# Attention context normalisation split between the Vector engine and GpSimd, with its own ready semaphore and a spread-out schedule

A Trainium2 kernel in raw Bass, reviewed for correctness before it was run.

## The reference

~~~python
import numpy as np
import jax
import jax.numpy as jnp
def _softmax(x, axis=-1):
    return jax.nn.softmax(x, axis=axis)
def _gelu(x):
    return jax.nn.gelu(x, approximate=True)
def _silu(x):
    return jax.nn.silu(x)
def _sigmoid(x):
    return jax.nn.sigmoid(x)
def _layernorm(x, axis=-1, eps=1e-05):
    m = jnp.mean(x, axis=axis, keepdims=True)
    v = jnp.var(x, axis=axis, keepdims=True)
    return (x - m) / jnp.sqrt(v + eps)
def _scatter_add(tgt, idx, src, axis=0):
    return tgt.at[idx].add(src)
def _segment_sum(src, seg, n):
    return jax.ops.segment_sum(src, seg, n)
kernel_name = 'mk_adaln_d1_jaxref_r4_297c4b'
def setup_inputs(seed: int=0):
    np.random.seed(seed)
    _w = jnp.asarray
    def _L0_attn_setup():
        import jax, jax.numpy as jnp
        import numpy as np
        H = 256
        NH = 16
        HD = H // NH
        EPS = 1e-05
        def _attn_block(x, ln_gamma, ln_beta, W_qkv, b_qkv, W_out, b_out):
            B, S, _ = x.shape
            mu = jnp.mean(x, axis=-1, keepdims=True)
            var = jnp.mean(jnp.square(x - mu), axis=-1, keepdims=True)
            xn = (x - mu) / jnp.sqrt(var + EPS) * ln_gamma + ln_beta
            qkv = jnp.einsum('bsh,oh->bso', xn, W_qkv) + b_qkv
            qkv = qkv.reshape(B, S, 3, NH, HD).transpose(2, 0, 3, 1, 4)
            q, k, v = (qkv[0], qkv[1], qkv[2])
            scores = jnp.einsum('bhqd,bhkd->bhqk', q, k) / jnp.sqrt(jnp.asarray(HD, x.dtype))
            probs = jax.nn.softmax(scores, axis=-1)
            ctx = jnp.einsum('bhqk,bhkd->bhqd', probs, v)
            ctx = ctx.transpose(0, 2, 1, 3).reshape(B, S, H)
            out = jnp.einsum('bsh,oh->bso', ctx, W_out) + b_out
            return x + out
        key = jax.random.key(seed)
        ks = jax.random.split(key, 5)
        b_qkv = float(np.sqrt(6.0 / (H + 3 * H)))
        b_out = float(np.sqrt(6.0 / (H + H)))
        return {'hidden_states': jax.random.normal(ks[0], (2, 512, H), dtype=jnp.float32), 'ln_gamma': jnp.ones((H,), jnp.float32), 'ln_beta': jnp.zeros((H,), jnp.float32), 'W_qkv': jax.random.uniform(ks[1], (3 * H, H), jnp.float32, -b_qkv, b_qkv), 'b_qkv': jnp.zeros((3 * H,), jnp.float32), 'W_out': jax.random.uniform(ks[2], (H, H), jnp.float32, -b_out, b_out), 'b_out': jnp.zeros((H,), jnp.float32)}
    _L0_attn_in = _L0_attn_setup()
    def _L0_ffn_setup():
        import jax, jax.numpy as jnp
        import numpy as np
        B, S, D, O, E, K = (2, 512, 256, 256, 8, 2)
        key = jax.random.key(seed)
        ks = jax.random.split(key, 6)
        def w(k, shape, fan_in):
            return jax.random.normal(k, shape, jnp.float32) * fan_in ** (-0.5)
        return {'x': jax.random.normal(ks[0], (B, S, D), jnp.float32), 'gate_w': w(ks[1], (E, D), D), 'gate_b': jnp.zeros((E,), jnp.float32), 'w1': w(ks[2], (E, D, O), D), 'b1': jnp.zeros((E, O), jnp.float32), 'w2': w(ks[3], (E, O, O), O), 'b2': jnp.zeros((E, O), jnp.float32), 'w3': w(ks[4], (E, O, O), O), 'b3': jnp.zeros((E, O), jnp.float32)}
    _L0_ffn_in = _L0_ffn_setup()
    _L0_c = _w((lambda *s: np.random.randn(*s).astype(np.float32) * 0.05)(2, 256))
    _L0_wmod = _w((lambda *s: np.random.randn(*s).astype(np.float32) * 0.05)(256, 6 * 256) * 256 ** (-0.5))
    _d = {'L0_attn_hidden_states': _L0_attn_in['hidden_states'], 'L0_attn_ln_gamma': _L0_attn_in['ln_gamma'], 'L0_attn_ln_beta': _L0_attn_in['ln_beta'], 'L0_attn_W_qkv': _L0_attn_in['W_qkv'], 'L0_attn_b_qkv': _L0_attn_in['b_qkv'], 'L0_attn_W_out': _L0_attn_in['W_out'], 'L0_attn_b_out': _L0_attn_in['b_out'], 'L0_ffn_gate_w': _L0_ffn_in['gate_w'], 'L0_ffn_gate_b': _L0_ffn_in['gate_b'], 'L0_ffn_w1': _L0_ffn_in['w1'], 'L0_ffn_b1': _L0_ffn_in['b1'], 'L0_ffn_w2': _L0_ffn_in['w2'], 'L0_ffn_b2': _L0_ffn_in['b2'], 'L0_ffn_w3': _L0_ffn_in['w3'], 'L0_ffn_b3': _L0_ffn_in['b3'], 'L0_c': _L0_c, 'L0_wmod': _L0_wmod}
    _x0 = _d['L0_attn_hidden_states']
    _d['L0_attn_hidden_states'] = jax.random.normal(jax.random.fold_in(jax.random.key(seed), 1), (2, 2048, 256), dtype=_x0.dtype)
    del _x0
    return _d
def reference(L0_attn_hidden_states, L0_attn_ln_gamma, L0_attn_ln_beta, L0_attn_W_qkv, L0_attn_b_qkv, L0_attn_W_out, L0_attn_b_out, L0_ffn_gate_w, L0_ffn_gate_b, L0_ffn_w1, L0_ffn_b1, L0_ffn_w2, L0_ffn_b2, L0_ffn_w3, L0_ffn_b3, L0_c, L0_wmod):
    def _L0_attn_ref(hidden_states, ln_gamma, ln_beta, W_qkv, b_qkv, W_out, b_out):
        import jax, jax.numpy as jnp
        import numpy as np
        H = 256
        NH = 16
        HD = H // NH
        EPS = 1e-05
        def _attn_block(x, ln_gamma, ln_beta, W_qkv, b_qkv, W_out, b_out):
            B, S, _ = x.shape
            mu = jnp.mean(x, axis=-1, keepdims=True)
            var = jnp.mean(jnp.square(x - mu), axis=-1, keepdims=True)
            xn = (x - mu) / jnp.sqrt(var + EPS) * ln_gamma + ln_beta
            qkv = jnp.einsum('bsh,oh->bso', xn, W_qkv) + b_qkv
            qkv = qkv.reshape(B, S, 3, NH, HD).transpose(2, 0, 3, 1, 4)
            q, k, v = (qkv[0], qkv[1], qkv[2])
            scores = jnp.einsum('bhqd,bhkd->bhqk', q, k) / jnp.sqrt(jnp.asarray(HD, x.dtype))
            probs = jax.nn.softmax(scores, axis=-1)
            ctx = jnp.einsum('bhqk,bhkd->bhqd', probs, v)
            ctx = ctx.transpose(0, 2, 1, 3).reshape(B, S, H)
            out = jnp.einsum('bsh,oh->bso', ctx, W_out) + b_out
            return x + out
        return _attn_block(hidden_states, ln_gamma, ln_beta, W_qkv, b_qkv, W_out, b_out)
    def _L0_ffn_ref(x, gate_w, gate_b, w1, b1, w2, b2, w3, b3):
        import jax, jax.numpy as jnp
        import numpy as np
        B, S, D, O, E, K = (2, 512, 256, 256, 8, 2)
        probs = jax.nn.softmax(x @ gate_w.T + gate_b, axis=-1)
        _, topi = jax.lax.top_k(probs, K)
        onehot = jax.nn.one_hot(topi, E, dtype=probs.dtype)
        cw = jnp.einsum('bske,bsk->bse', onehot, probs[..., :K])
        out = jnp.zeros(x.shape[:2] + (O,), x.dtype)
        for e in range(E):
            h = jax.nn.relu(x @ w1[e] + b1[e])
            h = jax.nn.relu(h @ w2[e] + b2[e])
            h = h @ w3[e] + b3[e]
            out = out + cw[..., e:e + 1] * h
        return out
    x = L0_attn_hidden_states
    mod = (_silu(L0_c) @ L0_wmod).reshape(L0_c.shape[0], 6, 1, -1)
    sa, ca, ga, sb, cb, gb = (mod[:, 0], mod[:, 1], mod[:, 2], mod[:, 3], mod[:, 4], mod[:, 5])
    ga = (2 * (ga >= 0) - 1) * jnp.maximum(jnp.abs(ga), 0.25)
    gb = (2 * (gb >= 0) - 1) * jnp.maximum(jnp.abs(gb), 0.25)
    h = _layernorm(x, axis=-1) * (1 + ca) + sa
    x = x + ga * _L0_attn_ref(h, L0_attn_ln_gamma, L0_attn_ln_beta, L0_attn_W_qkv, L0_attn_b_qkv, L0_attn_W_out, L0_attn_b_out)
    h = _layernorm(x, axis=-1) * (1 + cb) + sb
    x = x + gb * _L0_ffn_ref(h, L0_ffn_gate_w, L0_ffn_gate_b, L0_ffn_w1, L0_ffn_b1, L0_ffn_w2, L0_ffn_b2, L0_ffn_w3, L0_ffn_b3)
    return x
_drawn_inputs = setup_inputs
def setup_inputs(seed=0):
    import zlib
    import numpy as np
    out = dict(_drawn_inputs(seed))
    spreads = {'L0_attn_ln_gamma': (1.0, 0.6),
     'L0_attn_ln_beta': (0.0, 0.413),
     'L0_attn_b_qkv': (0.0, 0.34),
     'L0_attn_b_out': (0.0, 0.34),
     'L0_ffn_gate_b': (0.0, 0.688),
     'L0_ffn_b1': (0.0, 2.0),
     'L0_ffn_b2': (0.0, 2.0),
     'L0_ffn_b3': (0.0, 0.8)}
    factors = {'L0_ffn_w1': 2.73}
    for name, (base, spread) in spreads.items():
        noise = np.random.default_rng([zlib.crc32(name.encode()), seed]).standard_normal(out[name].shape)
        drawn = base * np.exp(spread * noise) if base else spread * noise
        out[name] = jnp.asarray(drawn.astype(out[name].dtype))
    for name, factor in factors.items():
        out[name] = (out[name] * factor).astype(out[name].dtype)
    return out
~~~

## The kernel before

This version passed the check below.

Parts that the change does not touch are left out, as marked.

~~~python
import concourse.bass as bass
from concourse import mybir
from contextlib import ExitStack
P = 128
B, S, H = 2, 2048, 256
HEADS, HD = 16, 16
EXPERTS = 8
EPS = 1e-5
FLOOR = 0.25
KC = H // P
CHUNK = 512
CHUNKS = S // CHUNK
TILES = CHUNK // P
STILES = S // P
HEADROWS = B * HEADS
PARTS = 3
TERMS = 6
TROWS = TERMS * HD
HEAD_DMAS = 2 * TERMS
VW = 32
C_COND, C_BQK, C_LNG, C_LNB = 0, 4, 8, 10
C_EB = 12
C_IOTA = 44
NCOLS = 52
R_BV, R_BO, R_GB = 0, H, 2 * H
NROWS = 2 * H + EXPERTS
SA, CA, GA, SB_, CB, GB = range(6)
M_CA, M_SA, M_GA, M_GB = range(4)
def build(nc, x, cols, rows, wmod, wqkv_t, wout_t, gate_t, w1, w2, w3, b3, ident, ident_b, out):
    f32, f32r, bf16, u32 = mybir.dt.float32, mybir.dt.float32r, mybir.dt.bfloat16, mybir.dt.uint32
    ALU, ACT, AX = mybir.AluOpType, mybir.ActivationFunctionType, mybir.AxisListType
    ds = bass.ds
    ctx = ExitStack()
    def sb(name, shape, dt=f32):
        return ctx.enter_context(nc.sbuf_tensor(name, shape, dt))
    def sem(name):
        return ctx.enter_context(nc.semaphore(name))
    with ctx:
        q_parts = nc.dram_tensor("q_parts", [PARTS, HEADROWS * HD, S], bf16, kind="Internal").ap()
        k_parts = nc.dram_tensor("k_parts", [PARTS, HEADROWS * HD, S], bf16, kind="Internal").ap()
# ... lines 41 to 74 left out
        free_at_first = piece(3)
        ctx_sum = [piece(TILES * (HD + 1)).rearrange("p (t n) -> p t n", t=TILES) for _ in range(2)]
        rec = [piece(4) for _ in range(B)]
        logits = sb("logits", [P, B, STILES, EXPERTS])
        mparts = [sb(f"mparts{n}", [P, PARTS, TILES], bf16) for n in range(2)]
# ... lines 80 to 82 left out
        def sb_early(name, shape, dt=f32):
            return early.enter_context(nc.sbuf_tensor(name, shape, dt))
        vall = sb_early("vall", [P, HEADROWS * STILES * HD])
        pall = sb_early("pall", [P, STILES * CHUNK])
        q6 = sb_early("q6", [P, 2, S], bf16)
# ... lines 88 to 93 left out
        def sb_late(name, shape, dt=f32):
            return late.enter_context(nc.sbuf_tensor(name, shape, dt))
# ... lines 96 to 99 left out
        with nc.sbuf_tensor("call", [P, HEADROWS * STILES * HD], f32) as call:
# ... lines 101 to 103 left out
        late.close()
        v_heads = vall[:, :].rearrange("p (g t d) -> p g t d", t=STILES, d=HD)
        ctx_q = call[:, :].rearrange("p (n d) -> p n d", d=HD)
        ctx_h = call[:, :].rearrange("p (b h t d) -> p b h t d", b=B, h=HEADS, d=HD)
        s1 = call[:, :].rearrange("p (u b n) -> p u b n", u=4, b=B)
        h_tile = s1[:, 0].rearrange("p b (t f) -> p b t f", f=H)
# ... lines 110 to 130 left out
        ps = ctx.enter_context(nc.psum_tensor("ps", [P, 8, CHUNK], f32))
        MISC, ACC = 7, 6
        RING = [u % 3 for u in range(15)] + [1]
        BACK = [4, 2, 4] + [3] * 12 + [2]
        SCORE, ST = 0, 3
# ... lines 136 to 141 left out
        wmod_in = sem("wmod_in")
        sig_done = sem("sig_done")
        cond_done = sem("cond_done")
        mod_mm = sem("mod_mm")
        mod_done = sem("mod_done")
        fixed_done = sem("fixed_done")
        dve_step = sem("dve_step")
        pool_step = sem("pool_step")
        var_ready = sem("var_ready")
        std_ready = sem("std_ready")
        ln1_done = sem("ln1_done")
        h_ready = sem("h_ready")
        xr_step = sem("xr_step")
        xr_done = sem("xr_done")
        rest_ready = sem("rest_ready")
        y_ready = sem("y_ready")
        xt_mm = sem("xt_mm")
        xn_ready = sem("xn_ready")
        qk_mm = sem("qk_mm")
        v_mm = sem("v_mm")
        part1_ready = sem("part1_ready")
        parts_ready = sem("parts_ready")
        v_ready = sem("v_ready")
        parts_out = [sem(f"parts_out{b}") for b in range(B)]
        head_in = [sem(f"head_in{s}") for s in range(2)]
        v_staged = sem("v_staged")
        scores_mm = sem("scores_mm")
        max_done = sem("max_done")
        top_done = sem("top_done")
        m_parts = sem("m_parts")
        mt_mm = sem("mt_mm")
        mt_copied = sem("mt_copied")
        m_in = [sem(f"m_in{s}") for s in range(2)]
        st_mm = sem("st_mm")
        exp_done = sem("exp_done")
        pv_mm = sem("pv_mm")
        acc_out = sem("acc_out")
        ctx_mm = sem("ctx_mm")
        ctx_read = sem("ctx_read")
        ctx_done = sem("ctx_done")
        c_copied = sem("c_copied")
        ct_mm = sem("ct_mm")
        ct_ready = sem("ct_ready")
        proj_mm = sem("proj_mm")
        proj_read = sem("proj_read")
        z_ready = sem("z_ready")
        ht_mm = sem("ht_mm")
        ht_ready = sem("ht_ready")
        gate_mm = sem("gate_mm")
        gl_read = sem("gl_read")
        logits_less = sem("logits_less")
        gate_exp = sem("gate_exp")
        cw_done = sem("cw_done")
        cwt_mm = sem("cwt_mm")
        cwt_ready = sem("cwt_ready")
        b3_mm = sem("b3_mm")
        acc_init = sem("acc_init")
        ht_low = sem("ht_low")
        raw_in = sem("raw_in")
        w_step = sem("w_step")
        w_split = sem("w_split")
        h_mm = sem("h_mm")
        relu_out = sem("relu_out")
        low_out = sem("low_out")
        l3_mm = sem("l3_mm")
        l3_out = sem("l3_out")
        o_out = [sem(f"o_out{b}") for b in range(B)]
        CONSTS = 7 * 16
        STEPS = HEADROWS * CHUNKS
        QUADS = STILES // 4
        OPS = 4 * TILES
        FLAT = EXPERTS * CHUNKS
        def wait_apart(eng, semaphore, value):
            eng.wait_ge(semaphore, value)
            eng.nop(nofuse=True)
        def on_two(ap, n):
            return ap.unsqueeze(1).to_broadcast([P, n, ap.shape[1]])
        block = ctx.enter_context(nc.Block())
        @block.sync
        def _(sp):
            sp.dma_start(cs[:, :], cols).then_inc(cols_in, 16)
            xv = x.rearrange("b (t p) f -> p b t f", p=P)
            for c in range(CHUNKS):
                for b in range(B):
                    t = ds(c * TILES, TILES)
                    sp.dma_start(xs[:, b, t, :], xv[:, b, t, :]).then_inc(x_in[c > 0], 16)
                if c == 0:
# ... lines 229 to 236 left out
            with sp.Fori(0, CHUNKS) as c:
                for b in range(B):
                    sp.wait_ge(parts_ready, c * (4 * B) + 4 * (b + 1))
                    for o in range(4):
                        row = (b * KC + o % KC) * P
                        dst = (q_parts, k_parts)[o // KC][:, row:row + P, ds(c * CHUNK, CHUNK)]
                        sp.dma_start(dst.rearrange("r p s -> p r s"), parts[:, b, o]).then_inc(parts_out[b], 16)
            def load_head(g, s):
                for term, (qr, kr) in enumerate(((0, 0), (0, 1), (0, 2), (1, 0), (1, 1), (2, 0))):
                    for dst, src, r in ((q6, q_parts, qr), (k6, k_parts, kr)):
                        sp.dma_start(dst[term * HD:(term + 1) * HD, s, :],
                                     src[r, ds(g * HD, HD), :]).then_inc(head_in[s], 16)
            def load_m(n, par, s, c):
                sp.wait_ge(mt_copied, n + 1)
                for r in range(PARTS):
                    sp.dma_start(q6[TROWS + r:TROWS + r + 1, s, c * CHUNK:(c + 1) * CHUNK],
                                 mrows[par][r * TILES:(r + 1) * TILES, :]).then_inc(m_in[par], 16)
            for b in range(B):
                sp.wait_ge(parts_out[b], 16 * 4 * CHUNKS)
# ... lines 256 to 280 left out
            for c in range(CHUNKS):
                for b in range(B):
                    sp.wait_ge(l3_out, 4 * (FLAT - CHUNKS + c + 1) + 2 * (b + 1))
                    t = ds(c * TILES, TILES)
                    sp.dma_start(ov[:, b, t, :], xs[:, b, t, :]).then_inc(o_out[b], 16)
            for b in range(B):
                sp.wait_ge(o_out[b], 16 * CHUNKS)
        @block.tensor
        def _(pe):
# ... lines 290 to 337 left out
            def scores(n, s, c, u):
                t, kb = u // 4, u % 4
                if not (isinstance(n, int) and n == 0 and u < 3):
                    pe.wait_ge(max_done, n * OPS + (u - BACK[u] + 1))
                q0 = c * CHUNK + t * P
                mm(ps[:, SCORE + RING[u], :], q6[0:TROWS, s, q0:q0 + P],
                   k6[0:TROWS, s, kb * CHUNK:(kb + 1) * CHUNK], start=True, stop=True).then_inc(scores_mm, 1)
            def m_transpose(n, par):
                pe.wait_ge(m_parts, n + 1)
                nc.tensor.transpose(mt_ps, mparts[par][:, :, :].rearrange("p r t -> p (r t)"),
                                    idb[:, :]).then_inc(mt_mm, 1)
            def pv(n, s, q):
                pe.wait_ge(exp_done, n * STILES + 4 * (q + 1))
                if q == 0 and not (isinstance(n, int) and n == 0):
                    pe.wait_ge(acc_out, n)
                for j in range(4):
# ... lines 354 to 356 left out
                last.then_inc(pv_mm, 1)
            def ctx_out(n, par):
                pe.wait_ge(acc_out, n + 1)
                for t in range(TILES):
# ... lines 361 to 413 left out
            pv(STEPS - 1, 1, QUADS - 1)
            pe.wait_ge(ctx_read, STEPS - 1)
            ctx_out(STEPS - 1, 1)
            def front(c, first):
# ... lines 418 to 516 left out
        def _(act):
# ... lines 518 to 556 left out
            pair(CHUNKS - 1, False, True)
            def acc_copy(n, par):
                act.wait_ge(pv_mm, (n + 1) * QUADS)
                nc.scalar.activation(acc_sb[:, par, :], acc_ps, ACT.Copy).then_inc(acc_out, 1)
            def m_copy(n, par, fresh, in_place):
                if not fresh:
                    act.wait_ge(m_in[par], in_place)
                act.wait_ge(mt_mm, n + 1)
                nc.scalar.activation(mrows[par][:, :], mt_ps, ACT.Copy).then_inc(mt_copied, 1)
            def steps(i, first, last):
                for s in range(2):
                    for c in range(CHUNKS):
                        n = i * (2 * CHUNKS) + (s * CHUNKS + c)
                        step0 = first and s == 0 and c == 0
                        for k in range(STILES):
# ... lines 572 to 574 left out
                            nc.scalar.activation(prob[:, k, :], ps[:, ST + RING[k], :], ACT.Exp,
                                                 scale=HD ** -0.5).then_inc(exp_done, 1)
                            if k == 4 and not step0:
                                if not (first and s == 0 and c < 3):
# ... lines 579 to 590 left out
            steps(HEADROWS // 2 - 1, False, True)
            act.wait_ge(ctx_mm, STEPS - 2)
            acc_copy(STEPS - 1, 1)
            act.wait_ge(ctx_done, STEPS)
            def front(c):
                for b in range(B):
                    if not (isinstance(c, int) and c == 0):
                        wait_apart(act, ct_mm, (c - 1) * B + (b + 1))
                    nc.scalar.activation(c_tile[b].rearrange("p t (h d) -> p h t d", d=HD),
                                         ctx_h[:, b, :, ds(c * TILES, TILES), :], ACT.Copy).then_inc(c_copied, 1)
                for b in range(B):
                    act.wait_ge(ct_mm, c * B + (b + 1))
# ... lines 603 to 607 left out
            def back(c):
# ... lines 609 to 611 left out
                for b in range(B):
                    wait_apart(act, ht_mm, c * B + (b + 1))
                    for k in range(KC):
                        args = dict(bias=modc[:, 0, k, b:b + 1], scale=modc[:, 1, k, b:b + 1])
                        nc.scalar.activation(ht_h[:, k, b, ds(c * CHUNK, CHUNK)], ps[:, 6 + k, :],
                                             ACT.Identity, **args)
                        nc.scalar.activation(hc_t[b][:, k, :], ps[:, 6 + k, :], ACT.Identity,
# ... lines 619 to 647 left out
        def _(dve):
            v = nc.vector
            count = [0]
            def step(ins):
                ins.then_inc(dve_step, 1)
                count[0] += 1
                dve.wait_ge(dve_step, count[0])
            v.memset(vs[:, :, :, :], 0.0).then_inc(dve_step, 1)
            v.memset(k6[96:128, :, :], 1.0)
            dve.wait_ge(dve_step, 1)
            count[0] = 1
            v.memset(vs[:, :, :, HD:HD + 1], 1.0).then_inc(fixed_done, 1)
            dve.wait_ge(cols_in, 16)
            dve.wait_ge(sig_done, 1)
            step(v.tensor_scalar(mneg, sig, 1.0, None, ALU.add))
            step(v.reciprocal(mres, mneg))
            step(v.tensor_tensor(silu, mres, cs[:, C_COND:C_COND + 4], ALU.mult))
            for k in range(KC):
                v.tensor_copy(cond_b[:, k], silu[:, k * B:(k + 1) * B].unsqueeze(2).to_broadcast([P, B, P])
                              ).then_inc(cond_done, 1)
            LN = 7
            def normalise(src, b, at, nth):
                for t in range(TILES):
                    last = v.bn_stats(stats[b][:, t, :], src(t))
                last.then_inc(dve_step, 1)
                wait_apart(dve, dve_step, at + 1)
                for t in range(TILES):
                    last = v.bn_aggr(mv[b][:, t, :], stats[b][:, t, :])
                last.then_inc(dve_step, 1)
                dve.wait_ge(dve_step, at + 2)
                v.tensor_scalar(var[b], mv[b][:, :, 1], EPS, None, ALU.add).then_inc(var_ready, 1)
                dve.wait_ge(std_ready, nth + 1)
                v.reciprocal(rstd[b], std[b]).then_inc(dve_step, 1)
                dve.wait_ge(dve_step, at + 3)
                v.tensor_tensor(std[b], rstd[b], rstd[b], ALU.mult).then_inc(dve_step, 1)
                dve.wait_ge(dve_step, at + 4)
                v.tensor_tensor(std[b], std[b], var[b], ALU.mult).then_inc(dve_step, 1)
                dve.wait_ge(dve_step, at + 5)
                v.tensor_scalar(std[b], std[b], -0.5, 1.5, ALU.mult, ALU.add).then_inc(dve_step, 1)
                dve.wait_ge(dve_step, at + 6)
                v.tensor_tensor(rstd[b], rstd[b], std[b], ALU.mult).then_inc(dve_step, 1)
                dve.wait_ge(dve_step, at + 7)
            def centred(dst, src, b, t):
                return v.tensor_scalar(dst, src, mv[b][:, t, 0:1], rstd[b][:, t:t + 1], ALU.subtract, ALU.mult)
            def x_tile(b, t):
                return xs[:, b, ds(t, 1), :].rearrange("p t f -> p (t f)")
            def first_norm(c, b, at):
                normalise(lambda t: x_tile(b, c * TILES + t), b, at, c * (2 * B) + b)
                v.tensor_copy(mean1[:, b, ds(c * TILES, TILES)], mv[b][:, :, 0])
                v.tensor_copy(rstd1[:, b, ds(c * TILES, TILES)], rstd[b])
                for t in range(TILES):
                    last = centred(h_tile[:, b, t, :], x_tile(b, c * TILES + t), b, t)
# ... lines 700 to 706 left out
            def split(c, b, at):
                for o in range(4):
                    dve.wait_ge(rest_ready, c * (4 * B) + (4 * b + o + 1))
                    v.tensor_copy(parts[:, b, o, 1, :], rest[:, o % 2, :]).then_inc(dve_step, 1)
                    dve.wait_ge(dve_step, at + o + 1)
                    v.tensor_tensor(parts[:, b, o, 2, :], rest[:, o % 2, :], parts[:, b, o, 1, :],
                                    ALU.subtract).then_inc(parts_ready, 1)
                for u in range(2):
                    dve.wait_ge(v_mm, c * (2 * B) + (2 * b + u + 1))
                    v.tensor_tensor(
                        v_heads[:, b * HEADS:(b + 1) * HEADS, ds(c * TILES + 2 * u, 2), :].rearrange(
                            "p h t d -> p t h d"),
                        ps[:, 6 + u, :].rearrange("p (t h d) -> p t h d", t=2, d=HD),
                        on_two(rs[:, R_BV:R_BV + H], 2).rearrange("p t (h d) -> p t h d", d=HD),
                        ALU.add).then_inc(v_ready, 1)
            NORMS, SPLITS = 2 * B * LN, B * 4
# ... lines 723 to 733 left out
            dve.wait_ge(x_in[0], 16 * B)
            base = count[0]
            for b in range(B):
                first_norm(0, b, base + b * LN)
            count[0] = base + B * LN
            dve.wait_ge(mod_mm, 1)
            dve.wait_ge(const_in, CONSTS)
            for b in range(B):
                def blk(i):
                    return ps[:, 3 * b + i // 2, (i % 2) * H:(i % 2 + 1) * H]
                v.tensor_scalar(mod[:, b, M_CA], blk(CA), 1.0, None, ALU.add)
                v.tensor_copy(mod[:, b, M_SA], blk(SA))
                for m, i in ((M_GA, GA), (M_GB, GB)):
                    v.tensor_scalar(gtmp[:, 0], blk(i), 0.0, 2.0, ALU.is_ge, ALU.mult)
                    step(v.tensor_scalar(gtmp[:, 1], blk(i), -1.0, FLOOR, ALU.mult, ALU.max))
                    step(v.tensor_tensor(gtmp[:, 1], blk(i), gtmp[:, 1], ALU.max))
                    step(v.scalar_tensor_tensor(mod[:, b, m], gtmp[:, 0], -1.0, gtmp[:, 1], ALU.add, ALU.mult))
                v.tensor_tensor(gah[:, b, 0], mod[:, b, M_GA], mod[:, b, M_CA], ALU.mult)
                step(v.tensor_tensor(gtmp[:, 0], mod[:, b, M_SA], rs[:, R_BO:R_BO + H], ALU.add))
                step(v.tensor_tensor(gah[:, b, 1], gtmp[:, 0], mod[:, b, M_GA], ALU.mult))
                v.tensor_tensor(b3g[:, b], b3s[:, :], mod[0:EXPERTS, b, M_GB], ALU.mult)
            cview = ps[:, 6, 0:2 * KC * B].rearrange("p (m k b) -> p m k b", m=2, k=KC)
            v.tensor_copy(modc[:, 0], cview[:, 0])
            v.tensor_scalar(modc[:, 1], cview[:, 1], 1.0, None, ALU.add).then_inc(mod_done, 1)
            dve.wait_ge(mod_done, 1)
            dve.wait_ge(x_in[1], 16 * B * (CHUNKS - 1))
            base = count[0]
            for b in range(B):
                second_norm(0, b, base + b * LN)
            base += B * LN
            with dve.Fori(0, CHUNKS - 1) as c:
                pair(c, c * (NORMS + SPLITS) + base, False)
            base += (NORMS + SPLITS) * (CHUNKS - 1)
            pair(CHUNKS - 1, base, True)
            base += SPLITS
            def maximum(n, par, o):
                dve.wait_ge(scores_mm, n * OPS + (o + 1))
                if o == 0 and not (isinstance(n, int) and n < 2):
                    dve.wait_ge(top_done, n - 1)
                v.tensor_reduce(mx[par][:, o // 4, o % 4:o % 4 + 1], ps[:, SCORE + RING[o], :],
                                AX.X, ALU.max).then_inc(max_done, 1)
            def top(n, par, fresh):
                dve.wait_ge(max_done, (n + 1) * OPS)
                if not fresh:
                    dve.wait_ge(m_parts, n - 1)
                v.tensor_reduce(mtop[par], mx[par], AX.X, ALU.max).then_inc(top_done, 1)
            def context(n, at, par):
                dve.wait_ge(ctx_mm, n + 1)
                v.tensor_reduce(ctx_sum[par], ctx_ps[:, :, :, 0:HD + 1].rearrange("p t g n -> p t n g"),
                                AX.X, ALU.add).then_inc(ctx_read, 1)
                dve.wait_ge(ctx_read, n + 1)
                v.reciprocal(rec[par], ctx_sum[par][:, :, HD]).then_inc(dve_step, 1)
                dve.wait_ge(dve_step, at + 1)
                v.tensor_tensor(ctx_q[:, ds(n * TILES, TILES), :], ctx_sum[par][:, :, 0:HD],
                                rec[par].unsqueeze(2).to_broadcast([P, TILES, HD]),
                                ALU.mult).then_inc(ctx_done, 1)
            def steps(i, first, last):
                for s in range(2):
                    for c in range(CHUNKS):
                        n = i * (2 * CHUNKS) + (s * CHUNKS + c)
                        for o in range(OPS):
                            if not (last and s == 1 and c >= 2):
                                maximum(n + 2, c % 2, o)
                            if o == 1 and not (last and s == 1 and c == CHUNKS - 1):
                                top(n + 1, (c + 1) % 2, first and s == 0 and c == 0)
                            if o == 3 and not (first and s == 0 and c < 2):
                                context(n - 2, n + (base - 2), c % 2)
            for n in range(2):
                for o in range(OPS):
                    maximum(n, n, o)
                if n == 0:
                    top(0, 0, True)
            steps(0, True, False)
            with dve.Fori(1, HEADROWS // 2 - 1) as i:
                steps(i, False, False)
            steps(HEADROWS // 2 - 1, False, True)
            for n in (STEPS - 2, STEPS - 1):
                context(n, n + base, n % 2)
            base += STEPS
            def proj_add(c, b, at):
                dve.wait_ge(proj_mm, c * B + (b + 1))
                for u in range(2):
                    last = v.tensor_tensor(z_tile[b][:, 2 * u:2 * u + 2, :],
                                           ps[:, 2 + 2 * b + u, :].rearrange("p (t f) -> p t f", f=H),
                                           on_two(mod[:, b, M_GA], 2), ALU.mult)
                last.then_inc(proj_read, 1)
                dve.wait_ge(proj_read, c * B + (b + 1))
                xt = xs[:, b, ds(c * TILES, TILES), :]
                v.tensor_tensor(xt, xt, z_tile[b], ALU.add).then_inc(dve_step, 1)
                wait_apart(dve, dve_step, at + 1)
                normalise(lambda t: x_tile(b, c * TILES + t), b, at + 1, c * B + (2 * B * CHUNKS + b))
                for t in range(TILES):
                    last = centred(z_tile[b][:, t, :], x_tile(b, c * TILES + t), b, t)
                last.then_inc(z_ready, 1)
            per = B * (1 + LN)
            dve.wait_ge(xr_done, HEADROWS // 2)
            with dve.Fori(0, CHUNKS) as c:
                for b in range(B):
                    proj_add(c, b, c * per + (base + b * (1 + LN)))
                for b in range(B):
                    for k in range(KC):
                        dve.wait_ge(ht_ready, c * (B * KC) + (b * KC + k + 1))
                        t = ds(c * CHUNK, CHUNK)
                        v.tensor_tensor(ht_l[:, k, b, t], hc_t[b][:, k, :], ht_h[:, k, b, t].bitcast(f32),
                                        ALU.subtract).then_inc(ht_low, 1)
                for b in range(B):
                    dve.wait_ge(gate_mm, c * B + (b + 1))
                    v.tensor_tensor(logits[:, b, ds(c * TILES, TILES), :],
                                    ps[:, b, 0:TILES * EXPERTS].rearrange("p (t e) -> p t e", e=EXPERTS),
                                    on_two(rs[:, R_GB:R_GB + EXPERTS], TILES), ALU.add).then_inc(gl_read, 1)
            base += per * CHUNKS
            count[0] = base
            NT = B * STILES
            wide = [P, NT, EXPERTS]
            def over(a):
                return a.unsqueeze(2).to_broadcast(wide)
            iota = on_two(cs[:, C_IOTA:C_IOTA + EXPERTS], NT)
            left, where, one, two = gate_t5
# ... lines 852 to 856 left out
            step(v.tensor_reduce(total, gate_p, AX.X, ALU.add))
            step(v.reciprocal(inv, total))
            step(v.tensor_tensor(left, gate_p, over(inv), ALU.mult))
            step(v.tensor_copy(gate_p, left))
            for chosen in (one, two):
                step(v.tensor_reduce(top, left, AX.X, ALU.max))
                step(v.tensor_tensor(where, left, over(top), ALU.is_lt))
                step(v.scalar_tensor_tensor(where, where, float(EXPERTS), iota, ALU.mult, ALU.add))
                step(v.tensor_reduce(at_top, where, AX.X, ALU.min))
                step(v.tensor_tensor(chosen, iota, over(at_top), ALU.is_equal))
                if chosen is one:
                    step(v.scalar_tensor_tensor(left, one, -2.0, left, ALU.mult, ALU.add))
            v.tensor_tensor(one, one, gate_p[:, :, 0:1].to_broadcast(wide), ALU.mult)
            step(v.tensor_tensor(two, two, gate_p[:, :, 1:2].to_broadcast(wide), ALU.mult))
            v.tensor_tensor(cw[:, :, :, :].rearrange("p b t e -> p (b t) e"), one, two,
                            ALU.add).then_inc(cw_done, 1)
# ... lines 873 to 884 left out
            with dve.Fori(0, EXPERTS // 2) as e2:
                for s in range(2):
                    with dve.Fori(0, CHUNKS) as c:
# ... lines 888 to 893 left out
                        for b in range(B):
                            for u in range(2):
                                dve.wait_ge(l3_mm, f * 4 + (2 * b + u + 1))
                                for t in (2 * u, 2 * u + 1):
                                    tile = xs[:, b, ds(c * TILES + t, 1), :].rearrange("p t f -> p (t f)")
                                    w = cw[:, b, ds(c * TILES + t, 1), ds(e2 * 2 + s, 1)].rearrange(
                                        "p t e -> p (t e)")
                                    last = v.scalar_tensor_tensor(
                                        tile, ps[:, 4 + 2 * b + u, (t % 2) * H:(t % 2 + 1) * H], w, tile,
                                        ALU.mult, ALU.add)
                                last.then_inc(l3_out, 1)
        @block.gpsimd
        def _(pool):
            g = nc.gpsimd
            pool.wait_ge(mod_done, 1)
            def modulate(c, b, at):
                h = h_tile[:, b]
                pool.wait_ge(ln1_done, c * B + (b + 1))
                g.tensor_tensor(h, h, on_two(mod[:, b, M_CA], TILES), ALU.mult).then_inc(pool_step, 1)
                pool.wait_ge(pool_step, at + 1)
                g.tensor_tensor(h, h, on_two(mod[:, b, M_SA], TILES), ALU.add).then_inc(h_ready, 1)
            def leave(c, b, first):
                for o in range(4):
                    if not (first and b == 0 and o < 2):
                        pool.wait_ge(parts_ready, c * (4 * B) + (4 * b + o - 1))
                    pool.wait_ge(part1_ready, c * (4 * B) + (4 * b + o + 1))
                    g.tensor_tensor(rest[:, o % 2, :], qk_f[:, o, :], parts[:, b, o, 0, :],
                                    ALU.subtract).then_inc(rest_ready, 1)
# ... lines 922 to 928 left out
            pair(0, True, False)
            with pool.Fori(1, CHUNKS - 1) as c:
                pair(c, False, False)
            pair(CHUNKS - 1, False, True)
            base = B * CHUNKS
            def stage_v(gi, s):
                g.tensor_copy(vs[:, s, :, 0:HD], v_heads[:, ds(gi, 1), :, :].rearrange(
                    "p g t d -> p (g t) d")).then_inc(v_staged, 1)
            def residual(i):
                for b in range(B):
                    x_t = xs[:, b, ds(i * 1, 1), :].rearrange("p t f -> p (t f)")
                    r = xr[:, b]
                    wide = [P, H]
                    chain = ((r, x_t, mean1[:, b, ds(i * 1, 1)].to_broadcast(wide), ALU.subtract),
                             (r, r, rstd1[:, b, ds(i * 1, 1)].to_broadcast(wide), ALU.mult),
                             (r, r, gah[:, b, 0], ALU.mult), (r, r, gah[:, b, 1], ALU.add))
                    for n, (o, a0, a1, op) in enumerate(chain):
                        g.tensor_tensor(o, a0, a1, op).then_inc(xr_step, 1)
                        wait_apart(pool, xr_step, i * (4 * B) + (4 * b + n + 1))
                    ins = g.tensor_tensor(x_t, x_t, r, ALU.add)
                ins.then_inc(xr_done, 1)
            STEP = 5
            def m_prepare(n, par, fresh):
                at = n * STEP + base
                if not fresh:
                    pool.wait_ge(mt_mm, n - 1)
                wait_apart(pool, top_done, n + 1)
                pa = mparts[par]
                g.tensor_scalar(mneg, mtop[par], -1.0, None, ALU.mult).then_inc(pool_step, 1)
                wait_apart(pool, pool_step, at + 1)
                g.tensor_copy(pa[:, 0, :], mneg).then_inc(pool_step, 1)
                pool.wait_ge(pool_step, at + 2)
                g.tensor_tensor(mres, mneg, pa[:, 0, :], ALU.subtract).then_inc(pool_step, 1)
                wait_apart(pool, pool_step, at + 3)
                g.tensor_copy(pa[:, 1, :], mres).then_inc(pool_step, 1)
                pool.wait_ge(pool_step, at + 4)
                g.tensor_tensor(mres2, mres, pa[:, 1, :], ALU.subtract).then_inc(pool_step, 1)
                wait_apart(pool, pool_step, at + 5)
                g.tensor_copy(pa[:, 2, :], mres2).then_inc(m_parts, 1)
            def steps(i, first, last):
                for s in range(2):
                    for c in range(CHUNKS):
                        n = i * (2 * CHUNKS) + (s * CHUNKS + c)
                        if c == 1 and not (last and s == 1):
                            if not (first and s == 0):
                                wait_apart(pool, pv_mm, (i * 2 + s) * (CHUNKS * QUADS))
                            stage_v(i * 2 + (s + 1), 1 - s)
                        if not (last and s == 1 and c == CHUNKS - 1):
                            m_prepare(n + 1, (c + 1) % 2, first and s == 0 and c == 0)
                        if s == 0 and c == 2:
                            residual(i)
            pool.wait_ge(v_ready, 2 * B * CHUNKS)
            pool.wait_ge(fixed_done, 1)
            stage_v(0, 0)
            m_prepare(0, 0, True)
            steps(0, True, False)
            with pool.Fori(1, HEADROWS // 2 - 1) as i:
                steps(i, False, False)
            steps(HEADROWS // 2 - 1, False, True)
            def split_expert(e, s, at):
                if not (isinstance(e, int) and e < 2):
                    wait_apart(pool, l3_mm, (e - 1) * (4 * CHUNKS))
                wait_apart(pool, raw_in, (e + 1) * (3 * 16))
                g.tensor_copy(exb[:, s, :], cs[:, ds(C_EB + e * (2 * KC), 2 * KC)])
                n = 0
                for slot in range(2):
                    g.tensor_copy(wx_h[:, s, slot], raw[:, slot]).then_inc(w_step, 1)
                    wait_apart(pool, w_step, at + (n + 1))
                    g.tensor_tensor(wx_l[:, s, slot], raw[:, slot], wx_h[:, s, slot].bitcast(f32),
                                    ALU.subtract).then_inc(w_step, 1)
                    n += 2
                for b in range(B):
                    pool.wait_ge(w_step, at + n)
                    g.tensor_tensor(w3g, raw[:, 2], on_two(mod[:, b, M_GB], KC), ALU.mult).then_inc(w_step, 1)
                    wait_apart(pool, w_step, at + (n + 1))
                    g.tensor_copy(wx_h[:, s, 2 + b], w3g).then_inc(w_step, 1)
                    pool.wait_ge(w_step, at + (n + 2))
                    g.tensor_tensor(wx_l[:, s, 2 + b], w3g, wx_h[:, s, 2 + b].bitcast(f32),
                                    ALU.subtract).then_inc(w_split if b else w_step, 1)
                    n += 3
            PER = 9
            pool.wait_ge(ctx_done, STEPS)
            pool.wait_ge(acc_init, B * CHUNKS)
            for e in range(2):
                split_expert(e, e, e * PER)
            with pool.Fori(1, EXPERTS // 2) as e2:
                for s in range(2):
                    split_expert(e2 * 2 + s, s, e2 * (2 * PER) + s * PER)
def kernel(**inputs):
    import ml_dtypes
    import numpy as np
    from concourse import bacc
    from concourse.bass_utils import run_bass_kernel_spmd
    a = {n.replace("L0_", ""): np.asarray(v) for n, v in inputs.items()}
    def columns(v):
        return v.reshape(-1, KC, P).transpose(2, 0, 1).reshape(P, -1)
    def repeated(v):
        return np.broadcast_to(v.reshape(1, -1), (P, v.size))
    cond = a["c"].reshape(B, KC, P).transpose(2, 1, 0).reshape(P, KC * B)
# ... lines 1028 to 1041 left out
    aps = {n: nc.dram_tensor(n, v.shape, mybir.dt.from_np(v.dtype), kind="ExternalInput").ap()
           for n, v in arrays.items()}
    out = nc.dram_tensor("out", (B, S, H), mybir.dt.float32, kind="ExternalOutput").ap()
# ... lines 1045 to 1047 left out
~~~

## The change

The change takes the per-step scaling of the attention context off the busy Vector engine. The Vector engine still sums the context parts out of PSUM and takes the reciprocal of the softmax denominator, but these are now two pieces placed two maxima apart, so the wait on `ctx_read` no longer stalls it. GpSimd does the final multiply into `ctx_q`, released by a new semaphore `rec_ready`. The two `ctx_sum` and `rec` buffers are handed back through `ctx_done`.

~~~diff
--- before.py
+++ after.py
@@ -177,8 +177,9 @@
         pv_mm = sem("pv_mm")
         acc_out = sem("acc_out")
         ctx_mm = sem("ctx_mm")
         ctx_read = sem("ctx_read")
+        rec_ready = sem("rec_ready")
         ctx_done = sem("ctx_done")
         c_copied = sem("c_copied")
         ct_mm = sem("ct_mm")
         ct_ready = sem("ct_ready")
@@ -776,18 +777,17 @@
                 dve.wait_ge(max_done, (n + 1) * OPS)
                 if not fresh:
                     dve.wait_ge(m_parts, n - 1)
                 v.tensor_reduce(mtop[par], mx[par], AX.X, ALU.max).then_inc(top_done, 1)
-            def context(n, at, par):
+            def context_sum(n, par):
                 dve.wait_ge(ctx_mm, n + 1)
+                if not (isinstance(n, int) and n < 2):
+                    dve.wait_ge(ctx_done, n - 1)
                 v.tensor_reduce(ctx_sum[par], ctx_ps[:, :, :, 0:HD + 1].rearrange("p t g n -> p t n g"),
                                 AX.X, ALU.add).then_inc(ctx_read, 1)
+            def context_rec(n, par):
                 dve.wait_ge(ctx_read, n + 1)
-                v.reciprocal(rec[par], ctx_sum[par][:, :, HD]).then_inc(dve_step, 1)
-                dve.wait_ge(dve_step, at + 1)
-                v.tensor_tensor(ctx_q[:, ds(n * TILES, TILES), :], ctx_sum[par][:, :, 0:HD],
-                                rec[par].unsqueeze(2).to_broadcast([P, TILES, HD]),
-                                ALU.mult).then_inc(ctx_done, 1)
+                v.reciprocal(rec[par], ctx_sum[par][:, :, HD]).then_inc(rec_ready, 1)
             def steps(i, first, last):
                 for s in range(2):
                     for c in range(CHUNKS):
                         n = i * (2 * CHUNKS) + (s * CHUNKS + c)
@@ -795,10 +795,13 @@
                             if not (last and s == 1 and c >= 2):
                                 maximum(n + 2, c % 2, o)
                             if o == 1 and not (last and s == 1 and c == CHUNKS - 1):
                                 top(n + 1, (c + 1) % 2, first and s == 0 and c == 0)
-                            if o == 3 and not (first and s == 0 and c < 2):
-                                context(n - 2, n + (base - 2), c % 2)
+                            if not (first and s == 0 and c < 2):
+                                if o == 3:
+                                    context_sum(n - 2, c % 2)
+                                elif o == 5:
+                                    context_rec(n - 2, c % 2)
             for n in range(2):
                 for o in range(OPS):
                     maximum(n, n, o)
                 if n == 0:
@@ -807,10 +810,10 @@
             with dve.Fori(1, HEADROWS // 2 - 1) as i:
                 steps(i, False, False)
             steps(HEADROWS // 2 - 1, False, True)
             for n in (STEPS - 2, STEPS - 1):
-                context(n, n + base, n % 2)
-            base += STEPS
+                context_sum(n, n % 2)
+                context_rec(n, n % 2)
             def proj_add(c, b, at):
                 dve.wait_ge(proj_mm, c * B + (b + 1))
                 for u in range(2):
                     last = v.tensor_tensor(z_tile[b][:, 2 * u:2 * u + 2, :],
@@ -964,8 +967,13 @@
                 pool.wait_ge(pool_step, at + 4)
                 g.tensor_tensor(mres2, mres, pa[:, 1, :], ALU.subtract).then_inc(pool_step, 1)
                 wait_apart(pool, pool_step, at + 5)
                 g.tensor_copy(pa[:, 2, :], mres2).then_inc(m_parts, 1)
+            def context(n, par):
+                wait_apart(pool, rec_ready, n + 1)
+                g.tensor_tensor(ctx_q[:, ds(n * TILES, TILES), :], ctx_sum[par][:, :, 0:HD],
+                                rec[par].unsqueeze(2).to_broadcast([P, TILES, HD]),
+                                ALU.mult).then_inc(ctx_done, 1)
             def steps(i, first, last):
                 for s in range(2):
                     for c in range(CHUNKS):
                         n = i * (2 * CHUNKS) + (s * CHUNKS + c)
@@ -974,8 +982,10 @@
                                 wait_apart(pool, pv_mm, (i * 2 + s) * (CHUNKS * QUADS))
                             stage_v(i * 2 + (s + 1), 1 - s)
                         if not (last and s == 1 and c == CHUNKS - 1):
                             m_prepare(n + 1, (c + 1) % 2, first and s == 0 and c == 0)
+                        if not (first and s == 0 and c < 2):
+                            context(n - 2, c % 2)
                         if s == 0 and c == 2:
                             residual(i)
             pool.wait_ge(v_ready, 2 * B * CHUNKS)
             pool.wait_ge(fixed_done, 1)
@@ -984,8 +994,10 @@
             steps(0, True, False)
             with pool.Fori(1, HEADROWS // 2 - 1) as i:
                 steps(i, False, False)
             steps(HEADROWS // 2 - 1, False, True)
+            for n in (STEPS - 2, STEPS - 1):
+                context(n, n % 2)
             def split_expert(e, s, at):
                 if not (isinstance(e, int) and e < 2):
                     wait_apart(pool, l3_mm, (e - 1) * (4 * CHUNKS))
                 wait_apart(pool, raw_in, (e + 1) * (3 * 16))
~~~

## The check

The check is the build for the chip, then a run in the instruction-level simulator with its race detector on. The run must end, and the outputs must be finite and agree with the reference within bounds. The ways it can end:

A. it passes
B. a data race: two accesses to the same memory (SBUF, PSUM or DRAM) that nothing orders, a PSUM bank conflict among them
C. a semaphore race: a wait that different increments can meet, or an increment or clear that is not ordered with a wait and can change what the wait sees
D. deadlock or hang: instructions wait on each other for ever, whether the build finds the cycle, the simulator stops, or the run times out
E. NaN or inf turns up in an output or on the way
F. wrong values: finite, but they differ from the reference by more than the check allows
G. a read of memory that was never written or still holds another tile's data, or an access out of bounds
H. the build refuses the kernel: no space, an operand or instruction that the hardware rules do not allow, or a check of the builder such as low-precision accumulation
I. the chip stops the program with an error

## The review, before the run

**Buffers `ctx_sum[par]` and `rec[par]`.** These now cross engines, so they carry the most risk.
- The Vector engine writes both. GpSimd reads both after `wait_apart(pool, rec_ready, n + 1)`.
- `rec_ready` sits on the reciprocal, which itself runs after `dve.wait_ge(ctx_read, n + 1)`. One wait therefore covers both operands.
- For reuse, `context_sum(n)` waits `ctx_done >= n - 1`, meaning contexts 0 to n-2 are finished. Context n-2 is the last reader of the same parity.
- `context_rec(n)` follows that wait in Vector order, so `rec[par]` is covered too.
- Skipping the wait for n < 2 is right, since neither buffer has an earlier reader in this phase.
- Parity agrees: `CHUNKS` is 4, so `c % 2` equals the parity of n-2. The tail uses `n % 2` on 126 and 127.

**Counts.** `STEPS` is 128.
- On both engines the loop covers n = 2..127, giving contexts 0..125. The tail adds 126 and 127.
- That makes 128 increments each of `ctx_read`, `rec_ready` and `ctx_done`. ACT and GpSimd wait for `ctx_done` at 128.
- In the rolled loop i runs 1..14. The smallest wait on `ctx_done` is 8 - 2 - 1 = 5, never negative.
- `ctx_done` has one incrementing engine, now GpSimd. `rec_ready` has only the Vector engine.

**`dve_step` bookkeeping.** The old context raised it once per step, and `base += STEPS` paid for that. Both are gone, so `proj_add` gets the right `base`. The new GpSimd work does not raise `pool_step`, so `at = n * STEP + base` in `m_prepare` holds.

**Deadlock.** This place deserves the least trust.
- In step n GpSimd runs `m_prepare(n + 1)` and then `context(n - 2)`. The first needs `top(n + 1)` at Vector o = 1. The second needs `context_rec(n - 2)` at o = 5 of the same step.
- Reaching o = 5 needs scores of step n+2 up to tile 5. If the tensor engine must first do `m_transpose` of n+1, the `m_parts` it needs comes before the context in GpSimd order.
- The next `m_prepare(n + 2)` needs `top(n + 2)`, in Vector step n+1. The new context wait adds nothing to that path.
- The new Vector wait in step n needs context n-4, which GpSimd issues in its step n-2. Its `rec_ready` came from Vector step n-2.
- `stage_v` at c == 1 now also follows context n-3, but it already waits for PV through step n-2. The values it stages are for the next head row, three steps later.
- In the tail, sum 126 needs `ctx_done` 125 (contexts through 124) and sum 127 needs 126. GpSimd has both inside its loop. No cycle was found.

**`call`, which `ctx_q` shares with first-phase views such as `h_tile`.** The first GpSimd write follows `rec_ready`, which follows `ctx_mm`, which follows `acc_out` and the front work of PE and ACT. Vector reads of the old views precede the reciprocal in order. ACT reads `ctx_h` only after `act.wait_ge(ctx_done, STEPS)`.

**Later aliasing.** The Vector engine's next data writes follow `proj_mm`, which depends on ACT's `c_copied` after `ctx_done` 128. GpSimd's writes in `split_expert` follow the same count. `ctx_done` now fires later than before and still carries the Vector and PE history.

**PSUM.** `ctx_ps` is still read only by the Vector reduce, with `ctx_read` on that instruction. The Trainium skill's PSUM page says GpSimd cannot touch PSUM. The operands it now uses (`ctx_sum`, `rec`, `call`) are SBUF.

**Build rules.** The multiply is fp32, three-dimensional, with a zero-step broadcast and a run-time offset. `residual` and `stage_v` already use such patterns on GpSimd. One more semaphore leaves the count near eighty, below the 256 on the core, of which some are reserved.

**Numerics.** The products are the same fp32 ones, and nothing is read before it is written.

What remains is code not shown: PE order and the SP waits in the step loop.

A 0.92, B 0.03, C 0.01, D 0.02, E 0.002, F 0.008, G 0.003, H 0.006, I 0.001

Forecast: A.

## The result

The version passed the check.

## Why

The version passed, so every order below held in the simulated run. The lines show why.

**Sum and reciprocal handed to GpSimd.** The Vector engine writes `ctx_sum[par]`, waits `dve.wait_ge(ctx_read, n + 1)`, then issues the reciprocal with `.then_inc(rec_ready, 1)`. The reciprocal can only run on a finished sum, so `wait_apart(pool, rec_ready, n + 1)` covers both operands of the multiply. Had `context` waited on `ctx_read` instead, it could have read `rec` before it was written.

**The two buffers handed back.** `dve.wait_ge(ctx_done, n - 1)` means contexts 0 to n-2 are finished, and n-2 is the previous user of the same parity. Sums 0 and 1 have no earlier user and skip it.
- With a threshold of n-2 this wait would no longer cover context n-2, the last reader of that buffer.
- With n+1, code order on the Vector engine is sum n and then reciprocal n. The sum would wait for context n, which waits for reciprocal n: a hang.
- Neither slip was run.

The other visible back-pressure would not replace this wait. At Vector step n+2, `top(n + 3)` waits for `m_parts` n+2, which is raised by `m_prepare(n + 1)`. GpSimd issues that one just before `context(n - 2)`, so it falls one context short. A path through the tensor engine's order may exist; those lines are left out.

**Counts.** The loops on both engines cover n = 2..127, giving contexts 0..125, and the tails add 126 and 127. `rec_ready` and `ctx_done` therefore end at 128, which meets `act.wait_ge(ctx_done, STEPS)`.

The old `context` raised `dve_step` once per step, and `base += STEPS` matched it. Both were removed together. With the addition kept, the first `wait_apart(dve, dve_step, at + 1)` in `proj_add` would ask for 128 increments that never come (not run). On GpSimd, `context` does not raise `pool_step`, so `at = n * STEP + base` stays right.

**Progress.** In GpSimd step n, `m_prepare(n + 1)` stands before `context(n - 2)`. The first needs `top(n + 1)` at Vector o = 1, the second the reciprocal at o = 5 of the same Vector step. The Vector wait in step n asks for context n-4, from GpSimd step n-2, whose reciprocal was issued in Vector step n-2. Each of these waits points to work that comes earlier in the step order; the maxima up to o = 5 also need the tensor engine's scores, whose order is largely left out. Whether the reverse GpSimd order would also run depends on tensor-engine lines left out.

**PSUM.** In the lines shown, `ctx_ps` is still read only by the Vector reduce, in the loop at o = 3 as before, and `ctx_read` still sits on that reduce. The release of the bank to the tensor engine stays on the same instruction, which now also waits on `ctx_done`.

**Output buffer.** `ctx_q` is a view of `call`. ACT reads it through `ctx_h` after `ctx_done` reaches 128, and that increment still sits on the instruction that writes `ctx_q`, now on GpSimd.

The pass does not show how much slack each wait has, nor whether the kernel became faster. The orders around the older views of `call` rest partly on lines left out; for those the passing race check is the evidence.

## On a chip

The pass says nothing of speed: the Trainium skill's GPSIMD page gives two-input elementwise work as about twice as slow there as on the Vector engine, with SBUF interfaces shared between the two, so the gain remains to be measured. No run on a chip is shown; the ordering itself rests on semaphores attached to the producing instructions, as the code shows.

## The review in hindsight

The forecast was right. The step that decided it was the reuse count: "`context_sum(n)` waits `ctx_done >= n - 1`, meaning contexts 0 to n-2 are finished", together with the parity check that makes n-2 the last reader. The second was pairing the removed `dve_step` increment with the removed `base += STEPS`, and the third was placing `m_prepare` before `context` in GpSimd order when looking for a cycle.

One flaw is real but small. The paragraph on `call` states that the first GpSimd write follows "the front work of PE and ACT" as if a shown line closed it. Much of that chain runs through tensor and ACT code that is left out, so it was partly an inference: shown lines such as `pe.wait_ge(acc_out, n + 1)` and ACT's `acc_copy` after `pair` support some of it, and the passing race check supports the rest. The closing remark about code not shown names PE order and SP waits, but not this.

## What to carry to other kernels

When a double-buffered step is split over two engines, two orders have to be made across the engines: a ready semaphore on the last producer, which must itself run after the other producers, and a return wait that covers the reader of two steps before, in place of the reuse order that the waits in one engine's own sequence gave. Work out that return threshold with numbers, and check that other back-pressure does not merely look sufficient. When an increment leaves a step counter that later waits are computed from, change the base in the same edit.
